# A change to a kernel

A Trainium2 kernel in Tile for eight cores. Each change is traced through the code before it is run; then its result is given, and at the end why.

## The inputs

From the reference program:

~~~python
kernel_name = 'mk_adaln_d1_jaxref_r8_e971c3'
~~~

The reference program's inputs, by name, type and shape, before any split over the cores:

~~~text
L0_attn_x: bfloat16 [1, 2048, 256]
L0_attn_w_qa: bfloat16 [256, 96]
L0_attn_q_a_norm_w: bfloat16 [96]
L0_attn_w_qb: bfloat16 [96, 3072]
L0_attn_w_kva: bfloat16 [256, 128]
L0_attn_kv_a_norm_w: bfloat16 [64]
L0_attn_w_kvb: bfloat16 [64, 4096]
L0_attn_w_o: bfloat16 [2048, 256]
L0_ffn_w_gate: bfloat16 [256, 8]
L0_ffn_wi_0: bfloat16 [8, 256, 128]
L0_ffn_wi_1: bfloat16 [8, 256, 128]
L0_ffn_wo: bfloat16 [8, 128, 256]
L0_c: bfloat16 [1, 256]
L0_wmod: bfloat16 [256, 1536]
~~~

## The kernel

This version passes the check below.

~~~python
import numpy as np
import ml_dtypes
import concourse.bass as bass
from concourse import mybir
BF = mybir.dt.bfloat16
F32 = mybir.dt.float32
ALU = mybir.AluOpType
ACTF = mybir.ActivationFunctionType
GROUPS = [list(range(8))]
S, D, H, NB = 2048, 256, 16, 16
QL, KL, DN, DR = 96, 64, 128, 64
SCALE = 1.0 / np.sqrt(192.0)
def input_shard_spec():
    ax = ("core_a", "core_b", "hbm")
    return {
        "L0_attn_w_qb": (None, ax),
        "L0_attn_w_kvb": (None, ax),
        "L0_attn_w_o": (ax, None),
    }
def _tables():
    inv = (1.0 / (10000.0 ** (np.arange(0, DR, 2, dtype=np.float32) / DR))).astype(np.float32)
    fr = np.outer(np.arange(S, dtype=np.float32), inv)
    emb = np.concatenate((fr, fr), -1)
    cos, sin = np.cos(emb), np.sin(emb)
    tok = np.concatenate((cos, sin), -1).reshape(2, 8, 8, 16, 128)
    tok = tok.transpose(2, 1, 3, 0, 4).reshape(8, 128, 2, 128)
    tra = np.stack((cos.T, sin.T), 1).reshape(DR, 2, 4, 512).transpose(2, 0, 1, 3)
    tra = np.concatenate((tra, tra), 1)
    con = np.zeros((128, 11, 128), np.float32)
    con[:, 0] = np.eye(128)
    con[:, 1] = np.triu(np.ones((128, 128)))
    con[:, 2] = -1e30 * np.tril(np.ones((128, 128)), -1)
    for e in range(8):
        con[e, 3 + e, :] = 1.0
    b = ml_dtypes.bfloat16
    return tok.astype(b), tra.astype(b), con.astype(b)
def kernel(tc, ins, outs):
    nc = tc.nc
    out = outs[0][0]
    x = ins["L0_attn_x"][0]
    tok_np, tra_np, con_np = _tables()
    tok_d = nc.inline_tensor(tok_np, name="tok_tab")
    tra_d = nc.inline_tensor(tra_np, name="tra_tab")
    con_d = nc.inline_tensor(con_np, name="con_tab")
    with tc.sbuf_pool(name="w", bufs=1) as wp, tc.sbuf_pool(name="a", bufs=2) as ap_, \
            tc.psum_pool(name="ps", bufs=1) as pp:
        def wt(shape, dt=BF, name=None):
            return wp.tile(shape, dt, name=name)
        def mm_ps(shape, dt=F32):
            return pp.tile(shape, dt, name="mm", tag="mm", bufs=2)
        pid = nc.sync.partition_id()
        xv = x.rearrange("(b r p) d -> r b p d", r=8, p=16)
        idt = wt([128, 3, 128], name="idt")
        esel = wt([128, 8, 128], name="esel")
        xt = [wt([128, D], name=f"xt{j}") for j in range(2)]
        cs = wt([128, 2, 128], name="cs")
        cT = wt([128, 2], name="cT")
        wmA = wt([128, 2, 512], name="wmA")
        wmB = wt([128, 2, 1024], name="wmB")
        wcat = wt([128, 2, 288], name="wcat")
        wqb = wt([QL, 384], name="wqb")
        wkvb = wt([KL, 512], name="wkvb")
        wo_a = wt([128, 2, 256], name="wo_a")
        wqn_b = wt([QL, 1], name="wqn_b")
        wkn_b = wt([KL, 1], name="wkn_b")
        wqn = wt([QL, 1], F32, name="wqn")
        wkn = wt([128, 1], F32, name="wkn")
        tra = [wt([128, 2, 512], name=f"tra{j}") for j in range(4)]
        wg = wt([128, 2, 8], name="wg")
        wi0 = [wt([128, 8, 128], name=f"wi0{k}") for k in range(2)]
        wi1 = [wt([128, 8, 128], name=f"wi1{k}") for k in range(2)]
        wo = wt([128, 8, 256], name="wo")
        wm = ins["L0_wmod"][:, :].rearrange("(k p) n -> p k n", p=128)
        nc.scalar.dma_start(out=cT[:], in_=ins["L0_c"][0].rearrange("(k p) -> p k", p=128))
        nc.scalar.dma_start(out=wmA[:], in_=wm[:, :, 0:512])
        nc.sync.dma_start(out=xt[0][:], in_=xv[bass.ds(pid, 1), 0:8])
        nc.sync.dma_start(out=idt[:], in_=con_d[:, 0:3, :])
        nc.sync.dma_start(out=wcat[:, :, 96:224], in_=ins["L0_attn_w_kva"][:, :].rearrange("(k p) n -> p k n", p=128))
        nc.sync.dma_start(out=wcat[:, :, 0:96], in_=ins["L0_attn_w_qa"][:, :].rearrange("(k p) n -> p k n", p=128))
        nc.sync.dma_start(out=cs[:], in_=tok_d[bass.ds(pid, 1)].rearrange("o p j d -> (o p) j d"))
        nc.sync.dma_start(out=xt[1][:], in_=xv[bass.ds(pid, 1), 8:16])
        nc.gpsimd.dma_start(out=wqn_b[:], in_=ins["L0_attn_q_a_norm_w"][:].rearrange("(p o) -> p o", o=1))
        nc.gpsimd.dma_start(out=wkn_b[:], in_=ins["L0_attn_kv_a_norm_w"][:].rearrange("(p o) -> p o", o=1))
        nc.sync.dma_start(out=wqb[:], in_=ins["L0_attn_w_qb"][:, :])
        nc.sync.dma_start(out=wkvb[:], in_=ins["L0_attn_w_kvb"][:, :])
        nc.sync.dma_start(out=tra[0][:], in_=tra_d[0])
        nc.sync.dma_start(out=tra[1][:], in_=tra_d[1])
        nc.sync.dma_start(out=wmB[:], in_=wm[:, :, 512:1536])
        nc.sync.dma_start(out=wo_a[:], in_=ins["L0_attn_w_o"][:, :].rearrange("(h p) n -> p h n", p=128))
        nc.sync.dma_start(out=tra[2][:], in_=tra_d[2])
        def after(dma, dep):
            tc.add_manual_dep(dma.ins, dep.ins.name,
                              mybir.DependencyInfo(mybir.DependencyClass.Sync, mybir.DependencyReason.DATA),
                              reason="bulk load after the gather's operands")
        bulk = [
            (wo[:], ins["L0_ffn_wo"][:, :, :].rearrange("e p n -> p e n")),
            (tra[3][:], tra_d[3]),
            (wg[:], ins["L0_ffn_w_gate"][:, :].rearrange("(k p) n -> p k n", p=128)),
            (wi0[0][:], ins["L0_ffn_wi_0"][:, 0:128, :].rearrange("e p m -> p e m")),
            (wi0[1][:], ins["L0_ffn_wi_0"][:, 128:256, :].rearrange("e p m -> p e m")),
            (wi1[0][:], ins["L0_ffn_wi_1"][:, 0:128, :].rearrange("e p m -> p e m")),
            (wi1[1][:], ins["L0_ffn_wi_1"][:, 128:256, :].rearrange("e p m -> p e m")),
            (esel[:], con_d[:, 3:11, :]),
        ]
        def load_after(dep):
            if bulk:
                dst, src = bulk.pop(0)
                after(nc.sync.dma_start(out=dst, in_=src), dep)
        ident = idt[:, 0]
        tri = idt[:, 1]
        nhalf = wt([128, 2], F32, name="nhalf")
        nc.gpsimd.memset(nhalf[:], -0.5)
        th = wt([128, 2], F32, name="th")
        nc.scalar.activation(out=th[:], in_=cT[:], func=ACTF.Tanh, scale=0.5)
        sc2 = wt([128, 2], F32, name="sc2")
        nc.vector.scalar_tensor_tensor(out=sc2[:], in0=th[:], scalar=1.0, in1=cT[:], op0=ALU.add, op1=ALU.mult)
        sc = wt([128, 2], name="sc")
        nc.vector.tensor_scalar(out=sc[:], in0=sc2[:], scalar1=0.5, scalar2=None, op0=ALU.mult)
        mod = wt([128, 8], F32, name="mod")
        def modcols(wm_, col0, dst):
            ps = mm_ps([128, 4])
            for m in range(4):
                for k in range(2):
                    nc.tensor.matmul(ps[:, m:m + 1], wm_[:, k, col0 + 128 * m:col0 + 128 * m + 128], sc[:, k:k + 1],
                                     start=(k == 0), stop=(k == 1))
            nc.vector.tensor_copy(out=mod[:, dst:dst + 2], in_=ps[:, 0:2])
            nc.vector.tensor_scalar(out=mod[:, dst + 2:dst + 4], in0=ps[:, 2:4], scalar1=1.0, scalar2=None, op0=ALU.add)
        modcols(wmA, 0, 0)
        def rot_cols(dst, src, n):
            d = dst.rearrange("p k (i two) -> p k i two", two=2)
            s = src.rearrange("p k (i two) -> p k i two", two=2)
            nc.gpsimd.tensor_scalar(out=d[:, :, :, 0], in0=s[:, :, :, 1], scalar1=-1.0, scalar2=0.0, op0=ALU.mult, op1=ALU.add)
            nc.gpsimd.tensor_copy(out=d[:, :, :, 1], in_=s[:, :, :, 0])
        rot_cols(wcat[:, :, 224:288], wcat[:, :, 160:224], 64)
        def ln_stats(src, sl, tag):
            st = ap_.tile([128, 6], F32, name="st" + tag)
            nc.vector.bn_stats(out=st[sl], in_=src[sl])
            mv = ap_.tile([128, 2], F32, name="mv" + tag)
            nc.vector.bn_aggr(out=mv[sl], in_=st[sl])
            rs = ap_.tile([128, 1], F32, name="rs" + tag)
            nc.gpsimd.tensor_scalar(out=rs[sl], in0=mv[sl, 1:2], scalar1=1e-5, scalar2=None, op0=ALU.add)
            nc.gpsimd.tensor_tensor(out=rs[sl], in0=rs[sl], in1=nhalf[sl, 0:1], op=ALU.pow)
            return mv, rs
        def ln_apply(src, stats, mi, sl, hT, psum, tag, split):
            mv, rs = stats
            xn = ap_.tile([128, 256], BF, name="xn" + tag)
            nc.vector.tensor_scalar(out=xn[sl], in0=src[sl], scalar1=mv[sl, 0:1], scalar2=rs[sl], op0=ALU.subtract, op1=ALU.mult)
            for k in range(2):
                ps = psum([128, 128], BF)
                nc.tensor.transpose(ps[:, sl], xn[sl, 128 * k:128 * k + 128], idt[sl, 0, sl])
                if k and split:
                    nc.scalar.activation(out=hT[k][:, sl], in_=ps[:, sl], func=ACTF.Identity, scale=mod[:, mi + 3:mi + 4],
                                         bias=mod[:, mi + 1:mi + 2])
                else:
                    nc.vector.tensor_scalar(out=hT[k][:, sl], in0=ps[:, sl], scalar1=mod[:, mi + 2 + k:mi + 3 + k],
                                            scalar2=mod[:, mi + k:mi + k + 1], op0=ALU.mult, op1=ALU.add)
        kq = [wt([128, 8, 256], name=f"kq{j}") for j in range(2)]
        va = [wt([128, 8, 72], name=f"va{j}") for j in range(2)]
        wvo_all = wt([128, 8, 256], name="wvo_all")
        nc.vector.memset(wkn[:], 1.0)
        nc.vector.tensor_copy(out=wkn[0:64], in_=wkn_b[:])
        nc.vector.tensor_copy(out=wqn[:], in_=wqn_b[:])
        ya = [wt([128, n, 256], name=f"ya{n}{k}") for k, n in enumerate((8, 8))]
        o_in = [wt([128, 8, 128], name=f"oin{g}") for g in range(2)]
        mine = [wt([128, 256], name=f"mine{j}") for j in range(2)]
        kt = [wt([128, 128], name=f"kt{j}") for j in range(2)]
        kT = [wt([128, 4, 8, 16], name=f"kT{i}") for i in range(4)]
        wn = wt([96, 128], name="wn")
        wc = wt([96, 2, 64], name="wc")
        wr = wt([96, 2, 64], name="wr")
        def big(shape, dt=F32):
            return pp.tile(shape, dt, name="s", tag="s", bufs=4)
        def warm(n):
            for _ in range(n):
                ps = big([128, 512])
                nc.tensor.matmul(ps[:], ident, tra[0][:, 0], start=True, stop=True)
        def p1_a(j):
            return ln_stats(xt[j], slice(0, 128), "p")
        def p1_b(j, stats):
            hT = [ap_.tile([128, 128], BF, name=f"hT{k}p") for k in range(2)]
            ln_apply(xt[j], stats, 0, slice(0, 128), hT, mm_ps, "p", True)
            return hT
        def p1_c(j, hT):
            y = big([128, 288])
            for k in range(2):
                nc.tensor.matmul(y[:], hT[k][:], wcat[:, k], start=(k == 0), stop=(k == 1))
            ss = ap_.tile([128, 2], F32, name="ss")
            junk = ap_.tile([128, 96], F32, name="junk")
            nc.scalar.activation(out=junk[:], in_=y[:, 0:96], func=ACTF.Square, scale=float(96 ** -0.5), accum_out=ss[:, 0:1])
            nc.scalar.activation(out=junk[:, 0:64], in_=y[:, 96:160], func=ACTF.Square, scale=0.125, accum_out=ss[:, 1:2])
            kr = ap_.tile([128, 128], F32, name="kr")
            nc.vector.tensor_tensor(out=kr[:], in0=y[:, 160:288], in1=cs[:, j], op=ALU.mult)
            nc.vector.tensor_tensor(out=kt[j][:, 64:128], in0=kr[:, 0:64], in1=kr[:, 64:128], op=ALU.add)
            rr = ap_.tile([128, 2], F32, name="rr")
            nc.gpsimd.tensor_scalar(out=rr[:], in0=ss[:], scalar1=1e-6, scalar2=None, op0=ALU.add)
            nc.gpsimd.tensor_tensor(out=rr[:], in0=rr[:], in1=nhalf[:, 0:2], op=ALU.pow)
            return y, rr
        def p1_d(j, y, rr):
            qn = ap_.tile([128, 96], BF, name="qn")
            nc.vector.tensor_scalar(out=kt[j][:, 0:64], in0=y[:, 96:160], scalar1=rr[:, 1:2], scalar2=None, op0=ALU.mult)
            nc.vector.tensor_scalar(out=qn[:], in0=y[:, 0:96], scalar1=rr[:, 0:1], scalar2=None, op0=ALU.mult)
            return qn
        def p1_e(j, qn):
            ps = big([128, 2, 128], BF)
            nc.tensor.transpose(ps[:, 0], kt[j][:], ident)
            nc.tensor.transpose(ps[0:96, 1], qn[:], ident)
            nc.vector.tensor_scalar(out=mine[j][:, 0:128], in0=ps[:, 0], scalar1=wkn[:], scalar2=None, op0=ALU.mult)
            return nc.scalar.activation(out=mine[j][0:96, 128:256], in_=ps[0:96, 1], func=ACTF.Copy, scale=wqn[:])
        cc, sems = None, []
        def send(dst, src, **pat):
            sem = sems.pop(0)
            inc = cc.remote_dma_broadcast_einops(dst, src, remote_sem=sem, **pat)
            cc.wait_inc(sem, inc, acquire=[dst])
        def gather(j):
            send(kq[j][:], mine[j][:], repeat="R p f -> S p R f")
            send(va[j][:, :, 0:64], kt[j][:, 0:64], repeat="R (b p) l -> S (R p) b l", sizes=dict(p=16))
        def kview(i):
            j, c = divmod(i, 2)
            return kq[j][:, :, 0:128].rearrange("q r (b p) -> q b r p", p=16)[:, 4 * c:4 * c + 4]
        def absorb_T():
            ps = mm_ps([128, 4, 128], BF)
            for h in range(2):
                nc.tensor.transpose(ps[:, h, 0:96], wqb[:, 192 * h:192 * h + 128], idt[0:96, 0, 0:96])
                nc.tensor.transpose(ps[:, 2 + h, 0:64], wkvb[:, 256 * h:256 * h + 128], idt[0:64, 0, 0:64])
                nc.tensor.transpose(ps[:, 2 + h, 64:128], wkvb[:, 256 * h + 128:256 * h + 256], idt[0:64, 0, 0:64])
            wT = wt([128, 4, 128], name="wT")
            nc.scalar.copy(out=wT[:, 0:2, 0:96], in_=ps[:, 0:2, 0:96])
            nc.scalar.copy(out=wT[:, 2:4], in_=ps[:, 2:4])
            return wT
        def absorb_mm():
            ps = mm_ps([128, 2, 64])
            for h in range(2):
                nc.tensor.matmul(ps[0:96, h], wT[:, h, 0:96], wT[:, 2 + h, 0:64], start=True, stop=True)
            nc.scalar.copy(out=wn[:], in_=ps[0:96].rearrange("p h n -> p (h n)"))
        wog = wt([128, 8, 256], name="wog")
        ga = wt([128, 256], F32, name="ga")
        gb = wt([128, 256], F32, name="gb")
        def late_weights():
            scb = wt([128, 2, 128], name="scb")
            for k in range(2):
                nc.vector.tensor_copy(out=scb[:, k], in_=sc[:, k:k + 1].broadcast_to([128, 128]))
            modcols(wmB, 256, 4)
            for col0, g, nm in ((0, ga, "ga"), (768, gb, "gb")):
                ps = mm_ps([128, 256])
                for k in range(2):
                    nc.tensor.matmul(ps[:], scb[:, k], wmB[:, k, col0:col0 + 256], start=(k == 0), stop=(k == 1))
                mg = wt([128, 256], F32, name=nm + "m")
                sg = wt([128, 256], F32, name=nm + "s")
                nc.vector.tensor_scalar(out=sg[:], in0=ps[:], scalar1=0.0, scalar2=2.0, op0=ALU.is_ge, op1=ALU.mult)
                nc.vector.tensor_scalar(out=sg[:], in0=sg[:], scalar1=-1.0, scalar2=None, op0=ALU.add)
                nc.vector.tensor_tensor(out=mg[:], in0=ps[:], in1=sg[:], op=ALU.mult)
                nc.vector.scalar_tensor_tensor(out=g[:], in0=mg[:], scalar=0.25, in1=sg[:], op0=ALU.max, op1=ALU.mult)
                yield
            ps = mm_ps([128, 256])
            for h in range(2):
                nc.tensor.matmul(ps[64 * h:64 * h + 64], wT[:, 2 + h, 64:128], wo_a[:, h], start=True, stop=True)
            wkn2 = wt([128, 1], F32, name="wkn2")
            wvo = wt([128, 256], name="wvo")
            nc.vector.tensor_copy(out=wkn2[0:64], in_=wkn_b[:])
            nc.vector.tensor_copy(out=wkn2[64:128], in_=wkn_b[:])
            nc.vector.scalar_tensor_tensor(out=wvo[:], in0=ps[:], scalar=wkn2[:], in1=ga[:], op0=ALU.mult, op1=ALU.mult)
            send(wvo_all[:], wvo[:], repeat="R p f -> S p R f")
            yield
            for e in range(8):
                nc.gpsimd.tensor_tensor(out=wog[:, e], in0=wo[:, e], in1=gb[:], op=ALU.mult)
            yield
        qts = {}
        rcs = wt([128, 4, 2, 4, 1], F32, name="rcs")
        def qproj(i):
            j, c = divmod(i, 2)
            qa = kq[j][0:96, :, 128:256].rearrange("q r (b p) -> q b r p", p=16)[:, 4 * c:4 * c + 4]
            qt = ap_.tile([128, 2, 512], BF, name="qt")
            qts[i] = qt
            t = []
            for k, w in enumerate((wc, wr)):
                ps = mm_ps([128, 512])
                nc.tensor.matmul(ps[:], w[:].rearrange("p h n -> p (h n)"), qa, start=True, stop=True)
                t_ = ap_.tile([128, 512], BF, name=f"t{k}")
                nc.vector.tensor_tensor(out=t_[:], in0=ps[:], in1=tra[i][:, k], op=ALU.mult)
                t.append(t_)
            yield
            pn = mm_ps([128, 512])
            nc.tensor.matmul(pn[:], wn[:], qa, start=True, stop=True)
            for h in range(2):
                if i < 2:
                    nc.scalar.copy(out=qt[0:64, h], in_=pn[64 * h:64 * h + 64])
                else:
                    nc.vector.tensor_copy(out=qt[0:64, h], in_=pn[64 * h:64 * h + 64])
                nc.vector.tensor_tensor(out=qt[64:128, h], in0=t[0][64 * h:64 * h + 64], in1=t[1][64 * h:64 * h + 64], op=ALU.add)
            yield
        okn = wt([1, 8], F32, name="okn")
        def count_safe():
            f = ap_.tile([128, 32], F32, name="f")
            r = rcs[:].rearrange("p i h s o -> p (i h s o)")
            nc.vector.tensor_scalar(out=f[:], in0=r, scalar1=float(np.exp(-60.0)), scalar2=None, op0=ALU.is_ge)
            f2 = ap_.tile([128, 32], F32, name="f2")
            cnt = ap_.tile([128, 1], F32, name="cnt")
            nc.vector.scalar_tensor_tensor(out=f2[:], in0=r, scalar=float(np.exp(50.0)), in1=f[:], op0=ALU.is_le,
                                           op1=ALU.mult, accum_out=cnt[:])
            cntb = ap_.tile([128, 1], BF, name="cntb")
            nc.vector.tensor_copy(out=cntb[:], in_=cnt[:])
            return cntb
        def share_safe(cntb):
            ps = mm_ps([1, 1])
            nc.tensor.matmul(ps[:], cntb[:], ones[:], start=True, stop=True)
            mine_ok = wt([1, 1], F32, name="mine_ok")
            nc.vector.tensor_copy(out=mine_ok[:], in_=ps[:])
            send(okn[:], mine_ok[:], repeat="R p f -> S p (R f)")
        def unsafe_flag():
            tot = ap_.tile([1, 1], F32, name="tot")
            nc.vector.reduce_sum(out=tot[:], in_=okn[:], axis=mybir.AxisListType.X)
            flag = wt([1, 1], mybir.dt.int32, name="flag")
            nc.vector.tensor_scalar(out=flag[:], in0=tot[:], scalar1=float(8 * 128 * 32), scalar2=None, op0=ALU.is_lt)
            return flag
        def exact(i):
            qt = qts[i]
            mx = ap_.tile([128, 8], F32, name="mx")
            for h in range(2):
                for sb in range(4):
                    part = ap_.tile([128, 4], F32, name="part")
                    for c in range(i + 1):
                        nk = 512 if c < i else 128 * sb + 128
                        ps = big([128, 512])
                        nc.tensor.matmul(ps[:, 0:nk], qt[:, h, 128 * sb:128 * sb + 128],
                                         kT[c][:].rearrange("q b r p -> q (b r p)")[:, 0:nk], start=True, stop=c < i)
                        if c == i:
                            nc.tensor.matmul(ps[:, 128 * sb:nk], idt[:, 2], ident, start=False, stop=True)
                        nc.vector.reduce_max(out=part[:, c:c + 1], in_=ps[:, 0:nk], axis=mybir.AxisListType.X)
                    nc.vector.reduce_max(out=mx[:, 4 * h + sb:4 * h + sb + 1], in_=part[:, 0:i + 1], axis=mybir.AxisListType.X)
            ng = ap_.tile([128, 8], BF, name="ng")
            nc.vector.tensor_scalar(out=ng[:], in0=mx[:], scalar1=-1.0, scalar2=None, op0=ALU.mult)
            ps = mm_ps([8, 128], BF)
            nc.tensor.transpose(ps[:], ng[:], ident)
            ngT = ap_.tile([8, 128], BF, name="ngT")
            nc.vector.tensor_copy(out=ngT[:], in_=ps[:])
            o = pp.tile([128, 2, 512], F32, name="o")
            ot = o[:, :, 0:260].rearrange("p h (s l) -> p h s l", l=65)
            for kb in range(4 * i + 4):
                j, b = divmod(kb, 8)
                r = max(0, kb - 4 * i)
                q0 = 128 * r
                kTb = kT[kb // 4][:, kb % 4].rearrange("q r p -> q (r p)")
                p = ap_.tile([128, 2, 512], BF, name="p", bufs=5)
                for h in range(2):
                    s = big([128, 512])
                    nc.tensor.matmul(s[:, q0:512], kTb, qt[:, h, q0:512], start=True, stop=False)
                    if kb >= 4 * i:
                        nc.tensor.matmul(s[:, q0:q0 + 128], ident, idt[:, 2], start=False, stop=False)
                    for sb in range(r, 4):
                        nc.tensor.matmul(s[:, 128 * sb:128 * sb + 128], esel[0:8, 4 * h + sb], ngT[:], start=False, stop=sb == 3)
                    nc.scalar.activation(out=p[:, h, q0:512], in_=s[:, q0:512], func=ACTF.Exp, scale=float(SCALE))
                for h in range(2):
                    for sb in range(r, 4):
                        nc.tensor.matmul(ot[:, h, sb], p[:, h, 128 * sb:128 * sb + 128], va[j][:, b, 0:65],
                                         start=(kb == 0 and sb == 0), stop=(kb == 4 * i + sb), skip_group_check=True)
            on = ap_.tile([128, 4, 128], BF, name="on")
            rc = rcs[:, i]
            nc.vector.reciprocal(out=rc, in_=ot[:, :, :, 64:65])
            nc.vector.tensor_tensor(out=on[:].rearrange("p s (h l) -> p h s l", h=2), in0=ot[:, :, :, 0:64],
                                    in1=rc.broadcast_to([128, 2, 4, 64]), op=ALU.mult)
            dst = o_in[i // 2][64 * (i % 2):64 * (i % 2) + 64]
            send(dst, on[:], rearrange="R (S p) b l -> S (b p) R l", sizes=dict(p=16))
        def attention():
            todo, o = [], {}
            def mask(i, kb, p):
                if i > 1 and kb >= 4 * i:
                    q0 = 128 * (kb - 4 * i)
                    nc.vector.tensor_tensor(out=p[:, :, q0:q0 + 128], in0=p[:, :, q0:q0 + 128],
                                            in1=idt[:, 1:2].broadcast_to([128, 2, 128]), op=ALU.mult)
            def av(i, kb, p):
                j, b = divmod(kb, 8)
                if kb == 0:
                    o[0] = pp.tile([128, 2, 512], F32, name="o")
                    o[1] = ap_.tile([128, 4, 128], BF, name="on")
                ot = o[0][:, :, 0:260].rearrange("p h (s l) -> p h s l", l=65)
                for h in range(2):
                    for sb in range(max(0, kb - 4 * i), 4):
                        nc.tensor.matmul(ot[:, h, sb], p[:, h, 128 * sb:128 * sb + 128], va[j][:, b, 0:65],
                                         start=(kb == 0 and sb == 0), stop=(kb == 4 * i + sb), skip_group_check=True)
                if kb < 4 * i + 2 or kb == 4 * i + 2 and i < 3:
                    return
                on = o[1]
                if i < 3:
                    sb = slice(0, 4)
                else:
                    sb = slice(0, 3) if kb == 4 * i + 2 else slice(3, 4)
                ns = sb.stop - sb.start
                rc = rcs[:, i, :, sb]
                nc.vector.reciprocal(out=rc, in_=ot[:, :, sb, 64:65])
                nc.vector.tensor_tensor(out=on[:, sb].rearrange("p s (h l) -> p h s l", h=2), in0=ot[:, :, sb, 0:64],
                                        in1=rc.broadcast_to([128, 2, ns, 64]), op=ALU.mult)
                if kb < 4 * i + 3:
                    return
                dst = o_in[i // 2][64 * (i % 2):64 * (i % 2) + 64]
                send(dst, on[:], rearrange="R (S p) b l -> S (b p) R l", sizes=dict(p=16))
            for i in range(4):
                for kb in range(4 * i + 4):
                    qt = qts[i]
                    q0 = 128 * max(0, kb - 4 * i)
                    kTb = kT[kb // 4][:, kb % 4].rearrange("q r p -> q (r p)")
                    neg = kb >= 4 * i and i < 2
                    p = ap_.tile([128, 2, 512], BF, name="p", bufs=5)
                    for h in range(2):
                        s = big([128, 512])
                        nc.tensor.matmul(s[:, q0:512], kTb, qt[:, h, q0:512], start=True, stop=not neg)
                        if neg:
                            nc.tensor.matmul(s[:, q0:q0 + 128], ident, idt[:, 2], start=False, stop=True)
                        ex = nc.scalar.activation(out=p[:, h, q0:512], in_=s[:, q0:512], func=ACTF.Exp, scale=float(SCALE))
                    if i:
                        load_after(ex)
                    todo.append((i, kb, p))
                    yield i, kb
                    if len(todo) > 1:
                        mask(*todo[-2])
                    if len(todo) > 2:
                        av(*todo.pop(0))
            mask(*todo[-1])
            while todo:
                av(*todo.pop(0))
        ones = wt([128, 1], name="ones")
        nc.vector.memset(ones[:], 1.0)
        x1s = [wt([128, 256], F32, name=f"x1{g}") for g in range(2)]
        hTs = [[wt([128, 128], name=f"hT{g}{k}") for k in range(2)] for g in range(2)]
        def project(g, sl, tail=False):
            n = sl.stop - sl.start
            tag = f"o{g}{sl.start}"
            psb = big if tail else mm_ps
            oT = ap_.tile([128, 8, n], BF, name="oT" + tag, bufs=1)
            for q in range(2):
                ps = psb([128, 4, n], BF)
                for r in range(4):
                    nc.tensor.transpose(ps[:, r], o_in[g][sl, 4 * q + r], idt[sl, 0, sl])
                if q and tail:
                    nc.scalar.copy(out=oT[:, 4 * q:4 * q + 4], in_=ps[:])
                else:
                    nc.vector.tensor_copy(out=oT[:, 4 * q:4 * q + 4], in_=ps[:])
            yield
            ps = psb([128, 256])
            for r in range(8):
                nc.tensor.matmul(ps[sl], oT[:, r], wvo_all[:, r], start=(r == 0), stop=(r == 7))
            nc.vector.tensor_tensor(out=x1s[g][sl], in0=ps[sl], in1=xt[g][sl], op=ALU.add)
            stats = ln_stats(x1s[g], sl, tag)
            yield
            yield
            yield
            ln_apply(x1s[g], stats, 4, sl, hTs[g], psb, tag, tail)
            yield
        def ffn(g, tail=False, mid=None):
            hT, x1 = hTs[g], x1s[g]
            tag = f"f{g}"
            psb = big if tail else mm_ps
            def small(shape, dt=F32, nm=""):
                return ap_.tile(shape, dt, name=nm + tag, bufs=1)
            def hidden(ww, q):
                hh = psb([128, 4, 128])
                for e in range(4):
                    for k in range(2):
                        nc.tensor.matmul(hh[:, e], ww[k][:, 4 * q + e], hT[k][:], start=(k == 0), stop=(k == 1))
                return hh
            yield
            lg = mm_ps([128, 8])
            for k in range(2):
                nc.tensor.matmul(lg[:], hT[k][:], wg[:, k], start=(k == 0), stop=(k == 1))
            ls = small([128, 8], nm="ls")
            nc.vector.tensor_copy(out=ls[:], in_=lg[:])
            m8 = small([128, 8], nm="m8")
            nc.vector.max(out=m8[:], in_=ls[:])
            ex = small([128, 8], nm="ex")
            nc.vector.tensor_scalar(out=ex[:], in0=ls[:], scalar1=m8[:, 0:1], scalar2=None, op0=ALU.subtract)
            ee = small([128, 8], nm="ee")
            nc.scalar.activation(out=ee[:], in_=ex[:], func=ACTF.Exp)
            gg, gs, gn = small([128, 8], nm="gg"), small([128, 1], nm="gs"), small([128, 8], BF, nm="gn")
            gT = small([8, 128], BF, nm="gT")
            it = small([128, 8, 128], BF, nm="it")
            def gates():
                nc.vector.scalar_tensor_tensor(out=gg[:], in0=ls[:], scalar=m8[:, 1:2], in1=ee[:], op0=ALU.is_ge, op1=ALU.mult, accum_out=gs[:])
                nc.vector.reciprocal(out=gs[:], in_=gs[:])
                nc.vector.tensor_scalar(out=gn[:], in0=gg[:], scalar1=gs[:], scalar2=0.5, op0=ALU.mult, op1=ALU.mult)
            def gatesT():
                ps = mm_ps([8, 128], BF)
                nc.tensor.transpose(ps[:], gn[:], ident)
                nc.vector.tensor_copy(out=gT[:], in_=ps[:])
            def gate_rows(q):
                G = mm_ps([128, 4, 128])
                for e in range(4):
                    nc.tensor.matmul(G[:, e], esel[0:8, 4 * q + e], gT[:], start=True, stop=True)
                return G
            def glu(tt, h0, h1, q):
                aa = ap_.tile([128, 4, 128], BF, name="aa")
                nc.vector.scalar_tensor_tensor(out=aa[:], in0=tt[:], scalar=1.0, in1=h0[:], op0=ALU.add, op1=ALU.mult)
                bb = ap_.tile([128, 4, 128], BF, name="bb")
                nc.vector.tensor_tensor(out=bb[:], in0=aa[:], in1=h1[:], op=ALU.mult)
                return bb
            bb = []
            if tail:
                hs, tt, h1s, bbs = [], [], [], []
                for q in range(2):
                    hs.append((hidden(wi0, q), hidden(wi1, q)))
                    tt_ = ap_.tile([128, 4, 128], BF, name="tt")
                    nc.scalar.activation(out=tt_[:], in_=hs[q][0][:], func=ACTF.Tanh, scale=0.5)
                    tt.append(tt_)
                    h1_ = ap_.tile([128, 4, 128], BF, name="h1")
                    nc.scalar.copy(out=h1_[:], in_=hs[q][1][:])
                    h1s.append(h1_)
                gates()
                bbs.append(glu(tt[0], hs[0][0], h1s[0], 0))
                gatesT()
                if mid:
                    mid()
                Gs = []
                for q in range(2):
                    G = gate_rows(q)
                    g_ = ap_.tile([128, 4, 128], BF, name="Gs")
                    nc.scalar.copy(out=g_[:], in_=G[:])
                    Gs.append(g_)
                bbs.append(glu(tt[1], hs[1][0], h1s[1], 1))
                for q in range(2):
                    nc.vector.tensor_tensor(out=it[:, 4 * q:4 * q + 4], in0=bbs[q][:], in1=Gs[q][:], op=ALU.mult)
            else:
                for q in range(2):
                    h0 = hidden(wi0, q)
                    tt_ = ap_.tile([128, 4, 128], BF, name="tt")
                    nc.scalar.activation(out=tt_[:], in_=h0[:], func=ACTF.Tanh, scale=0.5)
                    if q == 0:
                        gates()
                    yield
                    h1 = hidden(wi1, q)
                    yield
                    bb.append(glu(tt_, h0, h1, q))
                gatesT()
                yield
                for q in range(2):
                    G = gate_rows(q)
                    nc.vector.tensor_tensor(out=it[:, 4 * q:4 * q + 4], in0=bb[q][:], in1=G[:], op=ALU.mult)
                    yield
            ps = psb([128, 256])
            for e in range(8):
                nc.tensor.matmul(ps[:], it[:, e], wog[:, e], start=(e == 0), stop=(e == 7))
            ym = small([128, 256], BF, nm="ym")
            nc.vector.tensor_tensor(out=ym[:], in0=ps[:], in1=x1[:], op=ALU.add)
            for q in range(2 if tail else 1):
                nb = 4 if tail else 8
                rows = slice(64 * q, 64 * q + 16 * nb)
                send(ya[g][:, 4 * q:4 * q + nb], ym[rows], repeat="R (b p) f -> S (R p) b f", sizes=dict(p=16))
                r0 = 1024 * g + 512 * q
                nc.sync.dma_start(out=out[r0:r0 + 128 * nb].rearrange("(b q) d -> q b d", q=128), in_=ya[g][:, 4 * q:4 * q + nb])
            yield
        side = []
        def step():
            while side:
                try:
                    next(side[0])
                    return
                except StopIteration:
                    side.pop(0)
        def drain(g):
            for _ in g:
                pass
        ET = mybir.EngineType
        shared = [t[:] for t in (*kq, *ya, *o_in, wvo_all, okn)] + [t[:, :, 0:64] for t in va]
        with tc.manual_schedule(engines={ET.PE, ET.Activation, ET.DVE, ET.Pool}), \
                tc.collective(replica_groups=GROUPS, shared_outs=shared, sems=13) as cc:
            sems = list(cc.sems)
            st0 = p1_a(0)
            for j in range(2):
                nc.gpsimd.memset(mine[j][96:128, 128:256], 0.0)
                nc.gpsimd.memset(va[j][:, :, 64:65], 1.0)
            h0_ = p1_b(0, st0)
            st1 = p1_a(1)
            y0, rr0 = p1_c(0, h0_)
            warm(4)
            h1_ = p1_b(1, st1)
            qn0 = p1_d(0, y0, rr0)
            p1_e(0, qn0)
            gather(0)
            wT = absorb_T()
            y1, rr1 = p1_c(1, h1_)
            wqbr = wqb[:].rearrange("p (h n) -> p h n", h=2)[:, :, 128:192]
            nc.gpsimd.tensor_copy(out=wc[:], in_=wqbr)
            rot_cols(wr[:], wqbr, 64)
            absorb_mm()
            warm(3)
            nc.scalar.copy(out=kT[0][:], in_=kview(0))
            drain(qproj(0))
            warm(2)
            def second_half():
                qn1 = p1_d(1, y1, rr1)
                yield
                p1_e(1, qn1)
                gather(1)
                nc.vector.tensor_copy(out=kT[1][:], in_=kview(1))
                yield
            def kcopies():
                for i in (2, 3):
                    nc.vector.tensor_copy(out=kT[i][:], in_=kview(i))
                yield
            qp = [None] + [qproj(i) for i in (1, 2, 3)]
            pre = [project(0, slice(0, 128)), project(1, slice(0, 64)), project(1, slice(64, 128), True)]
            side.extend((second_half(), qp[1], qp[2], kcopies(), qp[3], late_weights(), pre[0], ffn(0), pre[1]))
            for i, kb in attention():
                if i == 0 or 1 < kb < 14:
                    step()
                if i == 3 and kb > 12:
                    warm(1)
                if kb == 4 * i + 3 and i < 3:
                    drain(qp[i + 1])
            warm(5)
            while side:
                step()
            for k, _ in enumerate(pre[2]):
                warm((2, 4, 4, 0, 1)[k])
                if k == 1:
                    cntb = count_safe()
                if k == 2:
                    share_safe(cntb)
            flag = []
            drain(ffn(1, True, lambda: flag.append(unsafe_flag())))
        bad = nc.values_load(flag[0][0:1, 0:1], min_val=0, max_val=1)
        with tc.If(bad != 0):
            with tc.collective(replica_groups=GROUPS, shared_outs=[t[:] for t in (*ya, *o_in)], sems=7) as cc:
                sems = list(cc.sems)
                for i in range(4):
                    drain(qproj(i))
                    exact(i)
                for g in range(2):
                    drain(project(g, slice(0, 128)))
                    drain(ffn(g, g == 1))
~~~

## The check

Each version is built for the chip and then run in the instruction-level simulator with its race detector on. The run must end, and the outputs must be finite and agree with the reference within bounds. A version can fail by a data race, a semaphore race, a deadlock, NaN or inf, wrong values, a read of memory that it has not written, or a refusal by the build. The simulator fills memory that was never written with NaN and refuses most reads of bytes that still belong to an earlier tile. Tile gives a tile its slot at its first write; tiles of one tag take their slots in the order in which the code first writes them, while other ready work may be reordered; a deadlock over slots is found when the kernel is built.

## Change 1, to the kernel above

~~~diff
--- before.py
+++ after.py
@@ -288,6 +288,8 @@
                     nc.vector.tensor_copy(out=qt[0:64, h], in_=pn[64 * h:64 * h + 64])
                 nc.vector.tensor_tensor(out=qt[64:128, h], in0=t[0][64 * h:64 * h + 64], in1=t[1][64 * h:64 * h + 64], op=ALU.add)
             yield
+        bt = wt([128, 1], F32, name='bt')
+        nc.vector.memset(bt[:], 120.0)
         okn = wt([1, 8], F32, name="okn")
         def count_safe():
             f = ap_.tile([128, 32], F32, name="f")
@@ -405,7 +407,7 @@
                         nc.tensor.matmul(s[:, q0:512], kTb, qt[:, h, q0:512], start=True, stop=not neg)
                         if neg:
                             nc.tensor.matmul(s[:, q0:q0 + 128], ident, idt[:, 2], start=False, stop=True)
-                        ex = nc.scalar.activation(out=p[:, h, q0:512], in_=s[:, q0:512], func=ACTF.Exp, scale=float(SCALE))
+                        ex = nc.scalar.activation(out=p[:, h, q0:512], in_=s[:, q0:512], func=ACTF.Exp, scale=float(SCALE), bias=bt[:])
                     if i:
                         load_after(ex)
                     todo.append((i, kb, p))
~~~

### Trace

1. Hunk 1 adds `bt = wt([128, 1], F32, name='bt')`, in the one-buffer pool `w` under its own tag, and `nc.vector.memset(bt[:], 120.0)`, placed between `qproj` and `okn`. Hunk 2 adds `bias=bt[:]` to the `Exp` in `attention()`. That call reads PSUM tag `s` (4 buffers) and writes `p` (tag `p`, 5 buffers, bf16). No semaphore, shape or index changes. The `Exp` in `exact()` is untouched.

2. Does `bt` have its bytes before the first read? The memset stands in the body of `kernel`, not inside a generator, so it is traced before `with tc.manual_schedule(...)` and before the first trip of `attention()`. It fills all 128 partitions. The name `bt` is used nowhere else, so no other tile shares its slot. The reader is ScalarE and the writer VectorE; Tile records this read-after-write and supplies the semaphore. Closed.

3. Is the operand legal? The Trainium skill's page on ScalarE activation LUTs says ACTIVATE computes func(scale * in + bias), with bias an immediate or a [128,1] per-partition pointer. `bt[:]` is that, in fp32 and in SBUF, while `s` has 128 partitions. Four bytes per partition, even padded, is small growth. Closed.

4. Does the new read disturb scheduling? Each `Exp` gains one dependency on a memset that completes early and is never repeated. `bt` is never rewritten, so no later write waits on a reader. The slot order of tags `s`, `p` and `o` is unchanged. No cycle arises.

5. What values come out? Trip i=0, kb=0: q0=0, `neg` true. The columns `s[:, 0:128]` get the triangular -1e30 added, and `SCALE` is 1/sqrt(192) = 0.0722. A masked element gives about -7.2e28 + 120, so exp is 0. An unmasked element gives exp(0.0722*s + 120). fp32 ends at 3.4e38, whose logarithm is about 88.7, so any scaled score above -31.3 overflows. That means any raw score above about -433.

6. Could every score lie below -433? Each query in the first block has its own diagonal key, and the latents are RMS-normalised before projection, so scores of both signs near zero are expected. With a score of 0, exp(120) is about 1.3e52, far outside fp32 and bf16, which share the exponent range. So `p` holds inf from the first trip. If the engine clamped to fp32 max instead, rounding to bf16 `p` would still give inf.

7. Does a softmax shift not cancel? In exact arithmetic exp(120) divides out between `ot[..., 0:64]` and `ot[..., 64:65]`. Here it is already inf. The matmul with `va[j][:, b, 0:65]` multiplies inf by values of both signs and, in column 64, by 1.0; the zeros of the mask also enter. The denominator becomes inf, the numerators become inf or NaN. `nc.vector.reciprocal(out=rc, ...)` gives 0, and `on` becomes inf*0 = NaN.

8. A middle trip, i=2, kb=8: q0=0 and `neg` is false, so `mask` multiplies `p` by `idt[:, 1:2]`. Inf times a zero of the triangle is NaN already in `p`. The last trip, i=3, kb=15, q0=384, does the same.

9. Can the fallback rescue the run? `count_safe` tests `rcs >= exp(-60)`; a reciprocal of 0 or NaN fails it, so the total falls below 8*128*32 = 32768, `flag` is 1 and `tc.If(bad != 0)` runs. `exact()` has no bias and subtracts the row maximum; it reads `kT`, `va`, and a `qt` redone by `qproj`, none of which the NaN reached. It resends `o_in` and `ya`, and `ffn` rewrites `out`. So final outputs could well be finite.

10. That does not remove the earlier values. Before the branch, `on` is sent to `o_in`, `project` and `ffn` carry the NaN into `ya`, and `nc.sync.dma_start(out=out[...])` stores it. The check's conditions ask for finite outputs, and NaN or inf on the way is a listed failure. The fallback's threshold of e^60 would catch a finite excess, but 120 exceeds the fp32 limit first.

11. Forecast: memory, ordering, operands and slots close. The certain event on every schedule is inf in `p` at the first unmasked `Exp`, with NaN in `on` after it. The remaining doubt is whether only the outputs are examined, in which case `exact()` could restore them.

Verdict before the run: it produces NaN or inf (chance of passing: 24 in 100).

### Result

The version produced NaN or inf.

~~~text
concourse.bass_interp.WorkerFailure: Worker process crashed during simulation: 1 (exit code 1), 2 (exit code 1), 3 (exit code 1), 4 (exit code 1), 5 (exit code 1), 6 (exit code 1), 7 (exit code 1), 8 (exit code 1)
Worker 1 raised bass_rust.NonfiniteError: dt.float32@s_341_set:[[512, 128], [1, 512]]_acted has 57408 nonfinite elements, 87.59765625%
(The other workers' errors are in this exception's `raised`, and on stderr.)
~~~

## Trying a fix

Steps 5 and 6 found it: fp32 overflow in the first Exp with `bt` at 120.0. Worker 1's 57408 nonfinite elements are 128*512 minus the 8128 strictly lower-triangle masked ones, every unmasked score. The shift must stay below fp32's exponent limit; only its value needs changing.

~~~diff
--- before.py
+++ after.py
@@ -290,5 +290,5 @@
             yield
         bt = wt([128, 1], F32, name='bt')
-        nc.vector.memset(bt[:], 120.0)
+        nc.vector.memset(bt[:], 8.0)
         okn = wt([1, 8], F32, name="okn")
         def count_safe():
~~~

With 8.0 a scaled score must exceed about 80.7 to overflow, and the common factor cancels between numerators and denominator. Masked scores still give 0. `count_safe` tests the shifted denominators, so its limits stay meaningful; a row beyond them would take `exact()`. No tile, dependency or count changes. The remaining risk is unexpectedly large scores, which seem unlikely with RMS-normalised latents. Chance of passing: 95 in 100.

The patched version passed the check.

The run confirms that 8.0 keeps the `Exp` finite and the outputs in bounds; it does not show whether `exact()` ran, and the patched version was not run on a chip. The patch cures the fault for the check and gives up only the shift's size. The cause's "The shift must stay below fp32's exponent limit" is too weak: scaled score plus shift must. The try's "a row beyond them would take `exact()`" is too narrow: the counts of all eight cores are added before the branch, so one such row sends every row on every core through `exact()`.

## Why change 1 failed

The rule is on the sum: `scale` times the score plus `bias` must stay below about 88.7, by the fp32 range and the func(scale * in + bias) of the Trainium skill's ScalarE page. Before the change the bias was 0, so the scaled scores alone had to stay below that limit, and the additive mask only lowered them. `count_safe` tests the reciprocals of the softmax denominators later and cannot protect the activation.

By the code, an infinite sum gives a reciprocal of 0, `count_safe` rejects it, and `exact()`, which has no bias, recomputes `o_in`, from which `project` and `ffn` rewrite `out`. If that branch works as written, it would replace these results; what stopped this run is the simulator's finiteness check at the activation.

On a chip. Only the checker objects to this; by the code and the pages no harm to the result on a chip follows (not run).

The trace in hindsight. The forecast was right. Step 5 decided it, with the limit near 88.7 and raw scores above about -433, which recount correctly. Step 6 guessed that scores lie near zero; the failing run shows that the unmasked raw scores of the reported tile lie above about -433, and no more. Its remark that a clamped fp32 maximum would still round to inf in bf16 assumes a rounding mode that is not printed, and the message reports an fp32 result instead. Steps 7, 8 and 10 follow NaN into `on`, `ya` and `out`; none of that was reached. Step 11's doubt, whether only outputs are examined, is settled: the activation itself is checked. Step 9's fallback was not reached in the failing run, and the passing run of the patched version does not show whether its flag was set.

To carry over. When a constant bias is added inside an exponential, compare scale times the largest expected input plus the bias with about 88.7 for fp32. A later normalisation or fallback does not spare the intermediate from the simulator's finiteness check.
